# A change to a kernel

A Trainium2 kernel in raw Bass. Each change is traced through the code before it is run; then its result is given, and at the end why.

## The inputs

From the reference program:

~~~python
kernel_name = 'mk_gnn_ffn_d1_gnn_r16_0cce89'
~~~

The reference program's inputs, by name, type and shape:

~~~text
x: float32 [3125, 256]
src: int32 [103125]
dst: int32 [103125]
edge_weight1: float32 [103125, 1]
L0_gnn_mW1: float32 [513, 256]
L0_gnn_mb1: float32 [256]
L0_gnn_ln_g: float32 [256]
L0_gnn_ln_b: float32 [256]
L0_gnn_mW2: float32 [256, 256]
L0_gnn_mb2: float32 [256]
L0_gnn_uW1: float32 [512, 256]
L0_gnn_ub1: float32 [256]
L0_gnn_uW2: float32 [256, 256]
L0_gnn_ub2: float32 [256]
L0_ffn_attention_mask: float32 [8, 1, 1, 256]
L0_ffn_wr: float32 [256, 1]
L0_ffn_br: float32 [1]
L0_ffn_w1: float32 [256, 1024]
L0_ffn_b1: float32 [1024]
L0_ffn_w2: float32 [1024, 256]
L0_ffn_b2: float32 [256]
~~~

## The kernel

This version passes the check below. Parts that the changes do not touch are left out, as marked.

~~~python
from contextlib import ExitStack
import concourse.bass as bass
from concourse import mybir
F32 = mybir.dt.float32
BF16 = mybir.dt.bfloat16
I32 = mybir.dt.int32
I16 = mybir.dt.int16
F32R = mybir.dt.float32r
ALU = mybir.AluOpType
ACT = mybir.ActivationFunctionType
AX_X = mybir.AxisListType.X
P = 128
NODES, D = 3125, 256
EDGES = 103125
NB = 125
BLOCKS = NODES // NB
COLS = 13
SUPERS = 62
EC = SUPERS * COLS
FULL = P - 1
EVEN = FULL // 16 * 16
TAIL = EDGES - FULL * EC
# ... lines 23 to 44 stand in the diff
    mW2, mb2 = io["L0_gnn_mW2"], io["L0_gnn_mb2"]
    uW1, ub1, uW2, ub2 = io["L0_gnn_uW1"], io["L0_gnn_ub1"], io["L0_gnn_uW2"], io["L0_gnn_ub2"]
    wr, br, w1, b1 = io["L0_ffn_wr"], io["L0_ffn_br"], io["L0_ffn_w1"], io["L0_ffn_b1"]
    w2, b2, out = io["L0_ffn_w2"], io["L0_ffn_b2"], io["out"]
    b_table = nc.dram_tensor("b_table", (NODES, D), F32, kind="Internal").ap()
# ... lines 50 to 56 stand in the diff
    with ExitStack() as whole:
        def alloc(stack, name, shape, dt):
            return stack.enter_context(nc.sbuf_tensor(name, shape, dt))
        def semaphore(stack, name):
            return stack.enter_context(nc.semaphore(name))
        h_sb = alloc(whole, "h_sb", [NB, BLOCKS, D], F32)
        identf = alloc(whole, "identf", [P, P], F32)
        exph = alloc(whole, "exph", [P, BLOCKS], F32)
# ... lines 65 to 69 left out
        wts = (alloc(whole, "uw1", [P, 4, D], F32), alloc(whole, "uw2", [P, 2, D], F32),
               alloc(whole, "ub1c", [P, 2], F32), alloc(whole, "ub2b", [P, D], F32), alloc(whole, "wrb", [P, D], F32),
               alloc(whole, "brb", [P, 1], F32))
        edge_mem = ExitStack()
        a_sb = alloc(edge_mem, "a_sb", [P, BLOCKS, 2, D], F32R)
        w2g = alloc(edge_mem, "w2g", [P, 2, D], F32)
        identb = alloc(edge_mem, "identb", [P, P], BF16)
        iota_n = alloc(edge_mem, "iota_n", [P, P], BF16)
        rec = alloc(edge_mem, "rec", [P, TILES, 8], BF16)
        rec_flat = rec[:, :, :].rearrange("p t w -> p (t w)")
# ... lines 80 to 86 stand in the diff
            def sem(name):
                return semaphore(ctx, name)
            a_mem = a_sb[:, :, :, :].rearrange("p b n d -> p (b n d)")
            src_i = a_mem[:, 0:EC].bitcast(I32)
            dst_i = a_mem[:, EC:2 * EC].bitcast(I32)
# ... lines 92 to 113 left out
            upto, jump = lists[:, 2 * BLOCKS:3 * BLOCKS, :], lists[:, 3 * BLOCKS:, :]
            recT = agg_all[:, 0:TG * P * 4].bitcast(BF16).rearrange("p (g r w) -> p g r w", g=TG, w=8)
            we8 = sb("we8", [P, SUPERS, BLOCKS + 1], BF16)
            sm = sb("sm", [P, 2, 2, BLOCKS + 1], F32)
            fresh_b = sb("fresh_b", [P, 2, BLOCKS + 1], F32)
            rows_b = sb("rows_b", [P, 4, BLOCKS], F32)
            dsum = sb("dsum", [P, SUPERS], F32)
# ... lines 121 to 130 stand in the diff
            tri = sb("tri", [P, P], BF16)
            onesb = sb("onesb", [P, P], BF16)
# ... lines 133 to 149 left out
            psX = ctx.enter_context(nc.psum_tensor("psX", [P, 512], F32))
            psV = ctx.enter_context(nc.psum_tensor("psV", [P, 512], F32))
            psK = ctx.enter_context(nc.psum_tensor("psK", [P, 6, 512], F32))
# ... lines 153 to 209 left out
            s_recT = [sem(f"s_recT{g}") for g in range(TG)]
            s_rx = sem("s_rx")
            s_locc = sem("s_locc")
            s_ewc = sem("s_ewc")
# ... lines 214 to 219 stand in the diff
            @block.sync
            def _(sp):
# ... lines 222 to 224 left out
                sp.dma_start(src_i[FULL:P, 0:TAIL], src[FULL * EC:EDGES].rearrange("(p t) -> p t", p=1)).then_inc(s_src, 16)
                sp.dma_start(w_last[WP:P, :], mW1[2 * D:2 * D + 1, :].broadcast_to([P - WP, D])).then_inc(s_last, 16)
# ... lines 227 to 236 left out
                sp.dma_start(rec_d[0:TILES * P, :].rearrange("(p t) w -> p (t w)", p=P),
                             rec[:, 0:TILES, :].rearrange("p t w -> p (t w)")).then_inc(s_zeroed, 16)
# ... lines 239 to 241 left out
                sp.wait_ge(s_scat, 16 * SUPERS)
# ... lines 243 to 253 left out
                sp.wait_ge(s_rows_out, 32 * TG)
# ... lines 255 to 259 left out
            def _(act):
# ... lines 261 to 266 left out
                act.dma_start(ew_f[FULL:P, 0:TAIL], ew[FULL * EC:EDGES, :].rearrange("(p t) a -> p (t a)", p=1)).then_inc(s_edges, 16)
                act.dma_start(dst_i[FULL:P, 0:TAIL], dst[FULL * EC:EDGES].rearrange("(p t) -> p t", p=1)).then_inc(s_edges, 16)
                def cast(i):
                    if i == 1:
                        act.wait_ge(s_edges, 96)
                        nc.scalar.activation(vals[:, :, 1], ew_f[:, :], ACT.Copy).then_inc(s_cast, 1)
                        nc.scalar.activation(g3[:, :], dst_i[:, :], ACT.Copy).then_inc(s_cast, 1)
# ... lines 274 to 276 left out
                    elif i == 6:
                        act.wait_ge(s_planes, 1)
                        nc.scalar.activation(vals[:, :, 2], g1[:, :], ACT.Copy).then_inc(s_cast, 1)
                    elif i == 10:
                        act.wait_ge(s_planes, 3)
                        nc.scalar.activation(vals[:, :, 4], g4[:, :], ACT.Copy).then_inc(s_cast, 1)
                    elif i == 14:
                        act.wait_ge(s_planes, 4)
                        nc.scalar.activation(vals[:, :, 3], g2[:, :], ACT.Copy).then_inc(s_cast, 1)
                for i in range(SUPERS // 2):
                    act.wait_ge(s_totp, i + 1)
                    nc.scalar.activation(tot[:, :, 2 * i:2 * i + 2].rearrange("p b s -> p s b"),
                                         psX[:, 0:2 * BLOCKS].rearrange("p (s b) -> p s b", s=2), ACT.Copy).then_inc(s_tot, 1)
# ... lines 290 to 296 left out
                def weight_rows(b):
                    nc.scalar.activation(a_sb[WP:P, b, :, :], w_parts[WP:P, :, :], ACT.Copy).then_inc(s_wrows, 1)
                def ab_rows(b):
                    act.wait_ge(s_ab, b + 1)
                    act.wait_ge(s_wrows, b + 1)
                    nc.scalar.activation(a_sb[0:NB, b, 0, :], psA[0:NB, 0:D], ACT.Copy).then_inc(s_hi, 1)
                    if b >= 2:
                        act.wait_ge(s_bst[b % 2], 16 * (b // 2))
                    nc.scalar.activation(b_out[:, b % 2, :], psB[0:NB, 0:D], ACT.Copy).then_inc(s_bo, 1)
                def turned(b):
# ... lines 307 to 309 left out
                    nc.scalar.activation(hT[:, b % 2, :, 0:NB], psX[:, 0:2 * P].rearrange(
                        "p (k n) -> p k n", k=2)[:, :, 0:NB], ACT.Copy).then_inc(s_hT, 1)
                def window(s):
# ... lines 313 to 315 left out
                    nc.scalar.activation(recw[:, s % 4, :, 0:PLANES], psK[:, s % 3, 0:PLANES * WIN].rearrange(
                        "p (n w) -> p w n", n=PLANES), ACT.Copy).then_inc(s_recw, 1)
# ... lines 318 to 323 left out
                for s in range(SUPERS):
# ... lines 325 to 333 left out
                    if s == 2 * BLOCKS + 2:
                        act.wait_ge(s_row, 1)
# ... lines 336 to 345 stand in the diff
                    nc.scalar.activation(ew_c[0:n, g, :, :], recT[0:n, g, :, 1:4].rearrange("t r n -> t n r"),
                                         ACT.Copy).then_inc(s_ewc, 1)
                act.wait_ge(s_tbl, 16)
                act.wait_ge(s_rows_in, 16)
            @block.gpsimd
            def _(pool):
# ... lines 352 to 361 left out
                pool.affine_select(out=tri[:, :], in_=onesb[:, :], compare_op=ALU.is_gt, fill=0.0, base=0,
                                   pattern=[[1, P]], channel_multiplier=-1).then_inc(s_pool, 1)
# ... lines 364 to 369 left out
                pool.memset(identf[:, :], 0.0).then_inc(s_pool, 1)
                pool.memset(exph[:, :], -0.5).then_inc(s_pool, 1)
                pool.wait_ge(s_pool, 10)
                pool.affine_select(out=identf[:, :], in_=identf[:, :], compare_op=ALU.not_equal, fill=1.0, base=0,
                                   pattern=[[-1, P]], channel_multiplier=1).then_inc(s_pool, 1)
                pool.wait_ge(s_pool, 11)
                pool.tensor_copy(identb[:, :], identf[:, :]).then_inc(s_pool, 1)
                pool.memset(to_all[:, :], 1.0).then_inc(s_pool, 1)
                pool.wait_ge(s_pool, 13)
                pool.affine_select(out=to_all[:, :], in_=to_all[:, :], compare_op=ALU.is_gt, fill=0.0, base=-(P - 2),
                                   pattern=[[0, P]], channel_multiplier=1).then_inc(s_to_all, 1)
                pool.iota(node_col[:, :], pattern=[[0, 1]], base=1, channel_multiplier=1,
                          allow_small_or_imprecise_dtypes=True).then_inc(s_to_all, 1)
                pool.memset(recw[:, :, :, :], 0.0).then_inc(s_pool, 1)
                pool.iota(k8[:, :], pattern=[[0, 1]], base=0, channel_multiplier=1,
# ... lines 385 to 394 stand in the diff
                    if i == 3:
                        pool.wait_ge(s_cast, 1)
                        pool.tensor_tensor(g1[:, :], ew_f[:, :], vals[:, :, 1], ALU.subtract).then_inc(s_planes, 1)
                    elif i == 5:
                        pool.wait_ge(s_cast, 3)
                        pool.tensor_scalar(g4[:, :], g4[:, :], MAGIC, None, ALU.add).then_inc(s_planes, 1)
                    elif i == 7:
                        pool.wait_ge(s_planes, 2)
                        pool.tensor_scalar(g4[:, :], g4[:, :], -MAGIC, None, ALU.add).then_inc(s_planes, 1)
# ... lines 404 to 406 left out
                    elif i == 15:
                        pool.wait_ge(s_cast, 5)
                        pool.tensor_scalar(g4[:, :], g4[:, :], -64.0, None, ALU.mult).then_inc(s_planes, 1)
# ... lines 410 to 445 left out
                pool.affine_select(out=vals[:, TAIL:EC, 0], in_=vals[:, TAIL:EC, 0], compare_op=ALU.is_gt, fill=0.0,
                                   base=FULL, pattern=[[0, EC - TAIL]], channel_multiplier=-1).then_inc(s_planes, 1)
                pool.wait_ge(s_upto, 1)
                pool.tensor_tensor(upto[:, :, :], upto[:, :, :], tot[:, :, :], ALU.subtract).then_inc(s_jump, 1)
                pool.wait_ge(s_jump, 1)
                pool.wait_ge(s_base, 1)
                pool.tensor_tensor(upto[:, :, :], upto[:, :, :], fresh[:, :, :], ALU.subtract).then_inc(s_jump, 1)
                pool.wait_ge(s_jump, 2)
                pool.tensor_tensor(upto[:, :, :], upto[:, :, :],
                                   rows_b[:, 3, :].unsqueeze(2).broadcast_to([P, BLOCKS, SUPERS]), ALU.add).then_inc(s_jump, 1)
# ... lines 456 to 458 left out
                pool.tensor_copy(jump[:, 0, :], upto[:, 0, :]).then_inc(s_jump, 1)
                pool.tensor_scalar(jump[:, BLOCKS, :], upto[:, BLOCKS - 1, :], -1.0, None, ALU.mult).then_inc(s_jump, 1)
# ... lines 461 to 471 left out
            def _(pe):
# ... lines 473 to 475 left out
                def totals(i):
# ... lines 477 to 479 left out
                    for t in range(0, COLS, 4):
                        mm = pe.matmul(psX[:, 0:2 * BLOCKS].rearrange("p (h b) -> p h b", h=2), onesb[:, :],
                                       four[:, i % 2, :, t, :], start=(t == 0), stop=(t == COLS - 1))
                    mm.then_inc(s_totp, 1)
                def count(i):
                    if i >= 3:
                        pe.wait_ge(s_sel, i - 2)
                    for h in range(2):
                        to = bank(2 * i + h)
                        pe.matmul(to[:, :, :], tri[:, :], eq[:, i % EQR, h, 1:COLS + 1, :], start=True, stop=False)
                        for d in range(1, COLS, 4):
                            mm = pe.matmul(to[:, d:COLS, :], onesb[:, :], four[:, i % 2, h, 0:COLS - d, :],
                                           start=False, stop=False)
                    mm.then_inc(s_cnt, 1)
                def bases(i):
                    pe.wait_ge(s_we, i + 1)
                    for h in range(2):
                        s = 2 * i + h
                        mm = pe.matmul(bank(s)[:, :, :], onesb[:, :],
# ... lines 499 to 512 left out
                for k in range(2):
                    mm = pe.matmul(psC[0:1, 0:D], bcol[:, k:k + 1], w2raw[:, k, :], start=(k == 0), stop=(k == 1))
                mm.then_inc(s_c, 1)
                def turn(b):
# ... lines 517 to 519 left out
                    for k in range(2):
                        mm = pe.transpose(psX[:, k * P:k * P + NB], h_sb[:, b, k * P:(k + 1) * P],
                                          identf[0:NB, 0:NB])
                    mm.then_inc(s_hx, 1)
                def tables(b):
# ... lines 525 to 528 left out
                    for n, to in enumerate((psA, psB)):
                        for k in range(2):
                            mm = pe.matmul(to[0:NB, 0:D], hT[:, b % 2, k, 0:NB], wij[:, k, n * D:(n + 1) * D],
# ... lines 532 to 535 left out
                def route(s):
# ... lines 537 to 539 left out
                    for t in range(COLS):
                        mm = pe.matmul(psK[:, s % 3, 0:PLANES * WIN], or_[:, s % 2, t, :],
# ... lines 542 to 558 left out
                for g in range(TG):
# ... lines 560 to 563 left out
                    for k, plane in enumerate((0, 4, 5)):
                        mm = pe.transpose(psR[:, g % 2, k, 0:n], recT[0:n, g, :, plane], identb[0:n, 0:n])
                    mm.then_inc(s_rx, 1)
            @block.vector
            def _(dve):
                links = [0]
                def link(ins):
                    links[0] += 1
                    ins.then_inc(s_dve, 1)
                    dve.wait_ge(s_dve, links[0])
# ... lines 574 to 591 left out
                def starts(i):
# ... lines 593 to 597 left out
                    V.tensor_tensor_scan(we8[:, 2 * i:2 * i + 2, :].rearrange("p s b -> p (s b)"),
                                         fresh_v,
                                         sm[:, 1, :, :].rearrange("p s b -> p (s b)"), 0.0, ALU.mult, ALU.add).then_inc(s_we, 1)
                    dve.wait_ge(s_we, i + 1)
                def select(i):
                    dve.wait_ge(s_rank, i + 1)
                    k, c = 2 * (i % 3), 2 * COLS
                    V.tensor_tensor(prod[:, :, :].rearrange("p (h t) b -> p h (t b)", h=2),
                                    psK[:, k:k + 2, 0:COLS * BLOCKS],
                                    eq[:, i % EQR, :, 1:COLS + 1, :].rearrange("p h t b -> p h (t b)"),
                                    ALU.mult).then_inc(s_sel, 1)
# ... lines 609 to 632 left out
                V.scalar_tensor_tensor(out=neg[:, :], in0=mv[:, :, 0], scalar=-1.0, in1=rstd[:, :], op0=ALU.mult,
                                       op1=ALU.mult).then_inc(s_rstd1, 1)
                V.tensor_scalar(f1[:, :], f1[:, :], 1.0, None, ALU.add).then_inc(s_f1, 1)
                dve.wait_ge(s_f1, 1)
                V.scalar_tensor_tensor(out=vals[:, :, 0], in0=blk[:, :], scalar=-float(NB), in1=f1[:, :], op0=ALU.mult,
                                       op1=ALU.add).then_inc(s_loc, 1)
                link(V.tensor_scalar(f2[:, :], place[:, :], -(WIN / 2 - 0.5), MAGIC_W, ALU.add, ALU.add))
                link(V.tensor_scalar(f2[:, :], f2[:, :], -MAGIC_W, None, ALU.add))
                link(V.tensor_scalar(r_all[:, :], f2[:, :], 1.0 / WIN, None, ALU.mult))
                link(V.tensor_tensor(q_all[:, :], place[:, :], f2[:, :], ALU.subtract))
                def flat(ap):
# ... lines 644 to 650 stand in the diff
                def targets():
                    dve.wait_ge(s_pool, 19)
                    dve.wait_ge(s_jump, 7)
                    link(V.scalar_tensor_tensor(out=jump[:, :, :], in0=we8[:, :, :].rearrange("p s b -> p b s"),
                                                scalar=k8[:, 0:1], in1=jump[:, :, :], op0=ALU.is_le, op1=ALU.mult))
                    link(V.tensor_reduce(dsum[:, :], jump[:, :, :].rearrange("p b s -> p s b"), AX_X, ALU.add))
                    V.tensor_scalar(dest[:, :], dsum[:, :], k16[:, 0:1], None, ALU.add).then_inc(s_dest, 1)
                def windows(s):
# ... lines 659 to 670 left out
                    V.tensor_tensor(oqv[:, s % 2, :, :, :],
                                    oq.unsqueeze(2).broadcast_to([P, COLS, PLANES, WIN]),
                                    vals[:, own, :].unsqueeze(3).broadcast_to([P, COLS, PLANES, WIN]),
                                    ALU.mult).then_inc(s_or, 1)
                def low(b):
                    dve.wait_ge(s_hi, b + 1)
                    dve.wait_ge(s_wrows, b + 1)
# ... lines 678 to 685 stand in the diff
                    windows(s)
                    b = s // 2
                    if s % 2 and b < BLOCKS:
                        low(b)
                    if s == 4:
                        targets()
                    if s == 2:
                        dve.wait_ge(s_weights, 16 * 7)
                        for k in range(2):
                            V.tensor_scalar(w2g[:, k, :], w2raw[:, k, :], gcol[:, k:k + 1], None, ALU.mult).then_inc(s_w2g, 1)
# ... lines 696 to 712 left out
        with ExitStack() as ctx:
            def sb(name, shape, dt):
                return alloc(ctx, name, shape, dt)
            def sem(name):
                return semaphore(ctx, name)
# ... lines 718 to 720 left out
            ohf = sb("ohf", [P, 2, 2, NB], F32R)
            g_rows = sb("g_rows", [P, RING, 2, D], F32)
            act1 = sb("act1", [P, RING, 2, D], F32)
            normed = sb("normed", [P, 2, 2, D], F32)
            nT = sb("nT", [P, 2, 2, 2, P], F32)
            high = sb("high", [P, 2, 2, D], F32R)
            low = sb("low", [P, 2, 2, D], F32R)
# ... lines 728 to 731 left out
            rstd_e = sb("rstd_e", [P, 2, 6], F32)
            shift = sb("shift", [P, 2, 6], F32)
# ... lines 734 to 742 stand in the diff
            s_plus_h = sem("s_plus_h")
            s_plus_ub = sem("s_plus_ub")
            s_one = sem("s_one")
            s_gather = [sem(f"s_gather{j}") for j in range(RING)]
# ... lines 747 to 759 left out
            s_nT = sem("s_nT")
# ... lines 761 to 764 left out
            s_ohf = sem("s_ohf")
            s_sum = sem("s_sum")
            s_agg = sem("s_agg")
# ... lines 768 to 770 left out
            def need(eng, sm_, value):
                if not isinstance(value, int) or value > 0:
                    eng.wait_ge(sm_, value)
            def has(t, lag):
                return not isinstance(t, int) or 0 <= t - lag < PAIRS
# ... lines 776 to 778 left out
            def draining(body):
# ... lines 780 to 782 left out
            def _(sp):
                def body(d):
                    for h in range(2):
                        first = d * RING + h * (RING // 2)
                        if not has(first, 0):
                            continue
                        own = bass.ds(2 * first, RING)
                        if not isinstance(d, int):
                            for k in range(h * (RING // 2), (h + 1) * (RING // 2)):
                                sp.wait_ge(s_gather[k], 32 * d)
                            sp.dma_start(idx_ring[:, h, :], idx_all[:, own]).then_inc(s_idx_in[h], 16)
                        need(sp, s_first, first - RING // 2)
                        sp.dma_start(loc_rows[:, h, :, :].rearrange("p t e -> p (t e)"),
                                     loc_d[own, :].rearrange("(a t) e -> a (t e)", a=1).broadcast_to([NB, RING * P])).then_inc(
                            s_loc_in[h], 16)
                        sp.dma_start(ohT[NB:P, h * (RING // 2):(h + 1) * (RING // 2), :, :].bitcast(F32).rearrange(
                            "k t n e -> k (t n) e"), ew_d[own, :, :].rearrange("t k e -> k t e")).then_inc(s_ew_in[h], 16)
# ... lines 800 to 802 left out
                draining(body)
            @block.gpsimd
            def _(pool):
# ... lines 806 to 810 left out
                def slot(t, d, j):
                    if has(t, 0):
                        need(pool, s_act1, t - RING + 1)
                        if not isinstance(d, int) and j % 3 == 0:
                            pool.wait_ge(s_idx_in[j // 3], 16 * (d - PEEL + 1))
                        pool.sem_inc(s_apart_pool, 1)
                        for n in range(2):
                            which = idx_all[:, 2 * t + n:2 * t + n + 1] if isinstance(d, int) else \
                                idx_ring[:, j // 3, 2 * (j % 3) + n:2 * (j % 3) + n + 1]
                            pool.indirect_dma_start(
                                g_rows[:, j, n, :], None, b_table[:, :],
                                bass.IndirectOffsetOnAxis(ap=which, axis=0)).then_inc(s_gather[j], 16)
                    if j % 3 == 0 and has(t, 9):
                        root(d, j)
                def body(d):
                    for j in range(RING):
                        slot(d * RING + j, d, j)
                        if isinstance(d, int) and d == 0 and j == RING - 1:
                            pool.memset(normed[:, :, :, D - 1:D], 1.0).then_inc(s_one, 1)
                            pool.memset(agg_all[:, :], 0.0).then_inc(s_clear, 1)
# ... lines 831 to 833 left out
                draining(body)
# ... lines 835 to 839 left out
                for g in range(BLOCKS // 5):
                    own = slice(5 * g, 5 * g + 5)
                    pool.wait_ge(s_plus_h, g + 1)
                    pool.tensor_tensor(x_sb[:, own, :], x_sb[:, own, :],
                                       wts[3][0:NB, :].unsqueeze(1).broadcast_to([NB, 5, D]), ALU.add).then_inc(s_plus_ub, 1)
            @block.scalar
            def _(act):
                def slot(t, d, j):
                    if has(t, 10):
                        g = (j - 10) // 3
                        act.wait_ge(s_rstd, 2 * d + g + 1)
                        need(act, s_nx, t - 11)
                        for n in range(2):
                            k = 2 * ((j - 10) % 3) + n
                            ins = nc.scalar.activation(normed[:, j % 2, n, 0:D - 1], act1[:, (j - 10) % RING, n, 0:D - 1],
                                                       ACT.Identity, scale=rstd_e[:, g % 2, k:k + 1],
                                                       bias=shift[:, g % 2, k:k + 1])
                        ins.then_inc(s_norm, 1)
                    if has(t, 13):
                        act.wait_ge(s_second, t - 12)
                        need(act, s_sum, t - 14)
                        nc.scalar.activation(high[:, (j - 13) % 2, :, :], ps2[:, (j - 13) % 2, :, :], ACT.Silu).then_inc(s_high, 1)
                    if has(t, 4):
                        act.wait_ge(s_hid, t - 3)
                        need(act, s_norm, t - 9)
                        nc.scalar.activation(act1[:, (j - 4) % RING, :, :], g_rows[:, (j - 4) % RING, :, :],
                                             ACT.Silu).then_inc(s_act1, 1)
                    if has(t, 13):
                        act.wait_ge(s_high, t - 12)
                        nc.scalar.activation(ps2[:, (j - 13) % 2, :, :], ps2[:, (j - 13) % 2, :, :], ACT.Silu).then_inc(s_msg, 1)
# ... lines 870 to 876 stand in the diff
                def bc(v):
                    return v.rearrange("(a n) -> a n", a=1)
                todo = [(wts[0][:, :, :], uW1.rearrange("(k p) n -> p k n", p=P)),
                        (wts[1][:, :, :], uW2.rearrange("(k p) n -> p k n", p=P)),
                        (wts[2][:, :], ub1.rearrange("(k p) -> p k", p=P)),
                        (wts[3][:, :], bc(ub2).broadcast_to([P, D])),
                        (wts[4][:, :], wr.rearrange("n a -> a n").broadcast_to([P, D])),
# ... lines 884 to 888 left out
                with act.Fori(PEEL, DG) as d:
                    body(d)
                draining(body)
                act.wait_ge(s_late, 16 * len(todo))
# ... lines 893 to 906 stand in the diff
                        if k % 3 == 0:
# ... lines 908 to 915 stand in the diff
                                               start=(part == 0), stop=(part == 1))
                        mm.then_inc(s_first, 1)
                    if has(t, 14):
# ... lines 919 to 937 stand in the diff
                        pe.wait_ge(s_nT, t - 11)
                        need(pe, s_low, t - 13)
                        for n in range(2):
                            for q in range(2):
                                mm = pe.matmul(ps2[:, k, n, :], nT[:, k, n, q, :], w2g[:, q, :],
                                               start=(q == 0), stop=(q == 1))
                        mm.then_inc(s_second, 1)
                def body(d):
                    prepare(d)
                    for j in range(RING):
                        slot(d * RING + j, d, j)
                filling(body)
                with pe.Fori(PEEL, DG) as d:
                    body(d)
                draining(body)
# ... lines 953 to 973 stand in the diff
                    g, par = (2 * d - 2, 0) if j < 3 else (2 * d - 1, 1)
                    m0, m1 = stat[:, par, :, 0, 1], stat[:, par, :, 1, 1]
                    q0, q1 = stat[:, par, :, 0, 2], stat[:, par, :, 1, 2]
                    done = g * 5
                    if n == 1:
                        dve.wait_ge(s_bn, 3 * g + 3)
                        need(dve, s_norm, 3 * g - 3)
                        need(dve, s_rstd, g)
                        V.tensor_tensor(delta[:, :], m0, m1, ALU.subtract).then_inc(s_var, 1)
                    elif n == 2:
                        V.tensor_tensor(mean2, m0, m1, ALU.add).then_inc(s_var, 1)
                    elif n == 3:
                        V.scalar_tensor_tensor(out=moment, in0=q0, scalar=D * LN_EPS, in1=q1, op0=ALU.add,
                                               op1=ALU.add).then_inc(s_var, 1)
                    elif n == 4:
                        dve.wait_ge(s_var, done + 1)
                        V.scalar_tensor_tensor(out=square[:, :], in0=delta[:, :], scalar=0.25, in1=delta[:, :], op0=ALU.mult,
                                               op1=ALU.mult).then_inc(s_var, 1)
                    else:
                        dve.wait_ge(s_var, done + 4)
                        V.scalar_tensor_tensor(out=var_e[:, par, :], in0=moment, scalar=1.0 / D, in1=square[:, :], op0=ALU.mult,
                                               op1=ALU.add).then_inc(s_var, 1)
                def shifts(t, d, j):
                    if not has(t, 9) or j % 3:
                        return
                    g, par = (2 * d - 3, 1) if j < 3 else (2 * d - 2, 0)
# ... lines 1000 to 1017 stand in the diff
                            dve.wait_ge(s_loc_in[k // 3], 16 * (d + 1 if j >= 1 else d))
# ... lines 1019 to 1029 stand in the diff
                        dve.wait_ge(s_gather[k], 32 * (d + 1 if j >= 2 else d))
                        V.tensor_tensor(g_rows[:, k, :, :], psH[:, j % 2, :, :], g_rows[:, k, :, :],
                                        ALU.add).then_inc(s_hid, 1)
                    if has(t, 4):
                        q = (j - 4) % RING
                        dve.wait_ge(s_act1, t - 3)
                        for n in range(2):
                            ins = V.bn_stats(stat[:, q // 3, 2 * (q % 3) + n, :, :].rearrange("p h w -> p (h w)"),
                                             act1[:, q, n, :])
                        ins.then_inc(s_bn, 1)
                    if has(t, 13):
# ... lines 1041 to 1055 stand in the diff
                alloc(whole, "w2s", [P, HC, D], F32), alloc(whole, "b2b", [P, D], F32))
        node_phase(nc, io, x_v, out_v, x_sb, h_sb, agg, identf, exph, score_d, wts)
def node_phase(nc, io, x_v, out_v, x_sb, h_sb, agg, identf, exph, score_d, wts):
    w1, b1, w2, b2 = io["L0_ffn_w1"], io["L0_ffn_b1"], io["L0_ffn_w2"], io["L0_ffn_b2"]
    with ExitStack() as ctx:
        def sb(name, shape, dt):
            return ctx.enter_context(nc.sbuf_tensor(name, shape, dt))
        def sem(name):
            return ctx.enter_context(nc.semaphore(name))
        def bank(name):
            return ctx.enter_context(nc.psum_tensor(name, [P, 512], F32))
# ... lines 1067 to 1070 left out
        CUT = (0, 320, GN)
# ... lines 1072 to 1114 left out
        s_sum = sem("s_sum_n")
# ... lines 1116 to 1137 left out
        def _(pool):
# ... lines 1139 to 1141 left out
            pool.affine_select(out=tri[:, :], in_=tri[:, :], compare_op=ALU.is_gt, fill=0.0, base=0,
                               pattern=[[-1, NB]], channel_multiplier=1).then_inc(s_con, 1)
# ... lines 1144 to 1197 left out
        def _(pe):
            def turn(g):
                for k in range(GB):
# ... lines 1201 to 1203 left out
                    for q in range(4):
                        from_ = (h_sb, agg)[q // 2]
                        mm = pe.transpose(psX[b % 2][:, q * P:q * P + NB], from_[:, b, (q % 2) * P:(q % 2 + 1) * P],
                                          identf[0:NB, 0:NB])
                    mm.then_inc(s_fx, 1)
            def first(g):
                pe.wait_ge(s_fT, g * GB + GB)
                for f in range(2):
                    for n in range(2):
# ... lines 1213 to 1215 left out
                        for q in range(4):
                            mm = pe.matmul(psU[o % 2][:, 0:CUT[n + 1] - CUT[n]], uw1[:, q, f * P:(f + 1) * P],
                                           fT[:, q, CUT[n]:CUT[n + 1]], start=(q == 0), stop=(q == 3))
                        mm.then_inc(s_u, 1)
            def second(g):
                pe.wait_ge(s_u1, g * 4 + 4)
                for k in range(GB):
# ... lines 1223 to 1225 left out
                    for q in range(2):
                        mm = pe.matmul(psY[b % 2][0:NB, 0:D], u1[:, q, k * NB:(k + 1) * NB], uw2[:, q, :],
# ... lines 1228 to 1236 left out
            def turn2(g):
                pe.wait_ge(s_x2, g + 1)
                for k in range(GB):
# ... lines 1240 to 1242 left out
                    for q in range(2):
                        mm = pe.transpose(psX[b % 2][:, q * P:q * P + NB], h_sb[:, b, q * P:(q + 1) * P], identf[0:NB, 0:NB])
                    mm.then_inc(s_gx, 1)
            def first2(g):
                pe.wait_ge(s_x2T, g * GB + GB)
                for hc in range(HC):
                    for n in range(2):
# ... lines 1250 to 1252 left out
                        for q in range(2):
                            mm = pe.matmul(psU[o % 2][:, 0:CUT[n + 1] - CUT[n]], w1s[:, q, hc * P:(hc + 1) * P],
                                           x2T[:, q, CUT[n]:CUT[n + 1]], start=(q == 0), stop=(q == 1))
                        mm.then_inc(s_f, 1)
            def second2(g):
                pe.wait_ge(s_g, (g + 1) * 2 * HC)
                for k in range(GB):
# ... lines 1260 to 1262 left out
                    for hc in range(HC):
                        mm = pe.matmul(psY[b % 2][0:NB, 0:D], gT[:, hc, k * NB:(k + 1) * NB], w2s[:, hc, :],
# ... lines 1265 to 1275 left out
        def _(dve):
# ... lines 1277 to 1308 left out
            def link(ins):
                links[0] += 1
                ins.then_inc(s_rank, 1)
                dve.wait_ge(s_rank, links[0])
# ... lines 1313 to 1316 left out
            for b in range(BLOCKS):
                lo, hi = b * NB, (b + 1) * NB
# ... lines 1319 to 1336 left out
            for b in range(BLOCKS):
                dve.wait_ge(s_bias, b + 1)
                dve.wait_ge(s_Y, b + 1)
                ins = V.scalar_tensor_tensor(out=x_sb[:, b, :], in0=agg[:, b, :], scalar=coef[:, b:b + 1],
# ... lines 1341 to 1360 left out
~~~

## The check

Each version is built for the chip and then run in the instruction-level simulator with its race detector on. The run must end, and the outputs must be finite and agree with the reference within bounds. A version can fail by a data race, a semaphore race, a deadlock, NaN or inf, wrong values, a read of memory that it has not written, or a refusal by the build. The simulator fills memory that was never written with NaN and refuses most reads of bytes that still belong to an earlier tile. The race detector takes semaphore waits and drains, with what follows from them, as order. Queue order serves between TensorE's matmuls and transposes, except in the row-tile case below; on another engine it does not order a compute instruction's write after an earlier compute instruction's read, whatever the distance. It also counts as data races, when nothing orders them, two engines on one PSUM bank and 32-partition quadrant, reads included; two matmuls from different row tiles of one tiling mode into one bank and quadrant; and two Pool instructions in which different Q7 cores both read or both write the same 16 partitions, the cores being counted from each operand's start partition. A wait on an engine's compute instruction covers its earlier compute instructions. Most reads of SBUF or PSUM bytes last written under another tensor's name are refused, padding included.

## Change 1, to the kernel above

~~~diff
--- before.py
+++ after.py
@@ -23,22 +23,24 @@
 WIN = 16
 PLANES = 6
 RING = 6
-TILES = (EDGES + BLOCKS * (WIN - 1 + P - 1)) // P
-TILES += TILES % 2
-PAIRS = TILES // 2
+PAIRS = (EDGES + BLOCKS * (WIN - 1 + 2 * P - 1)) // (2 * P)
+TILES = 2 * PAIRS
+PG = -(-PAIRS // P)
 TG = -(-TILES // P)
 ROWS = TILES * P + P * WIN + P
 DG = PAIRS // RING
 EQR = 4
 LAST = 15
 PEEL = 3
+SPAN = 4
 H = 1024
 HC = H // P
 TOPK = int(0.5 * NODES) - 1
 LN_EPS = 1e-5
 MAGIC = 12582912.0
+assert (DG - PEEL) % SPAN == 0 and PAIRS % 3 == 0
 assert NODES == NB * BLOCKS and 0 < TAIL <= EC and (COLS * P + BLOCKS * (WIN - 1)) // WIN <= P
-MAGIC_W, MAGIC_P = MAGIC * WIN, MAGIC * P
+MAGIC_W, MAGIC_P = MAGIC * WIN, MAGIC * 2 * P
 def build(nc, io):
     x, src, dst, ew = io["x"], io["src"], io["dst"], io["edge_weight1"]
     mW1, mb1, ln_g, ln_b = io["L0_gnn_mW1"], io["L0_gnn_mb1"], io["L0_gnn_ln_g"], io["L0_gnn_ln_b"]
@@ -50,7 +52,7 @@
     rec_d = nc.dram_tensor("rec_d", (ROWS, 8), BF16, kind="Internal").ap()
     loc_d = nc.dram_tensor("loc_d", (TG * P, P), BF16, kind="Internal").ap()
     ew_d = nc.dram_tensor("ew_d", (TG * P, 3, P), F32, kind="Internal").ap()
-    tile_block_d = nc.dram_tensor("tile_block_d", (TG, P), I32, kind="Internal").ap()
+    pair_block_d = nc.dram_tensor("pair_block_d", (PG, P), I32, kind="Internal").ap()
     score_d = nc.dram_tensor("score_d", (BLOCKS, NB), F32, kind="Internal").ap()
     x_v = x.rearrange("(b p) d -> p b d", p=NB)
     out_v = out.rearrange("(b p) d -> p b d", p=NB)
@@ -80,7 +82,7 @@
         loc_e = rec_flat[:, 0:TILES]
         idx_all = rec_flat[:, TILES:3 * TILES].bitcast(I32)
         node_col = alloc(edge_mem, "node_col", [P, 1], F32)
-        tile_block = alloc(edge_mem, "tile_block", [1, TG * P], I32)
+        pair_block = alloc(edge_mem, "pair_block", [1, PG * P], I32)
         with ExitStack() as ctx:
             def sb(name, shape, dt):
                 return alloc(ctx, name, shape, dt)
@@ -121,10 +123,10 @@
             dest = sb("dest", [P, SUPERS], I32)
             k8 = sb("k8", [P, 1], F32)
             k16 = sb("k16", [P, 1], F32)
-            tid = sb("tid", [P, TG], F32)
-            tb_c = sb("tb_c", [P, TG, BLOCKS], F32)
-            tb_f = sb("tb_f", [P, TG], F32)
-            tb_i = sb("tb_i", [P, TG], I32)
+            tid = sb("tid", [P, PG], F32)
+            tb_c = sb("tb_c", [P, PG, BLOCKS], F32)
+            tb_f = sb("tb_f", [P, PG], F32)
+            tb_i = sb("tb_i", [P, PG], I32)
             or_ = sb("or_", [P, 2, COLS, P], BF16)
             oqv = sb("oqv", [P, 2, COLS, PLANES, WIN], BF16)
             recw = sb("recw", [P, 4, WIN, 8], BF16)
@@ -214,6 +216,7 @@
             s_rows_out = sem("s_rows_out")
             s_rec = sem("s_rec")
             s_tb = sem("s_tb")
+            s_tid = sem("s_tid")
             s_tbd = sem("s_tbd")
             s_tbl = sem("s_tbl")
             block = ctx.enter_context(nc.Block())
@@ -336,10 +339,10 @@
                         act.wait_ge(s_centred, 2)
                         act.dma_start(w2g[P - 1:P, 1, :], rowf[0:1, :]).then_inc(s_rows_in, 16)
                         act.wait_ge(s_tb, 1)
-                        act.dma_start(tile_block_d.rearrange("g p -> p g"), tb_i[:, :],
+                        act.dma_start(pair_block_d.rearrange("g p -> p g"), tb_i[:, :],
                                       allow_slow_non_contiguous=True).then_inc(s_tbd, 16)
                         act.wait_ge(s_tbd, 16)
-                        act.dma_start(tile_block[:, :], tile_block_d.rearrange("(a g) p -> a (g p)", a=1)).then_inc(s_tbl, 16)
+                        act.dma_start(pair_block[:, :], pair_block_d.rearrange("(a g) p -> a (g p)", a=1)).then_inc(s_tbl, 16)
                 for g in range(TG):
                     n = min(P, TILES - g * P)
                     act.wait_ge(s_recT[g], 16)
@@ -385,10 +388,11 @@
                           allow_small_or_imprecise_dtypes=True).then_inc(s_pool, 1)
                 pool.iota(k16[:, :], pattern=[[0, 1]], base=0, channel_multiplier=WIN,
                           allow_small_or_imprecise_dtypes=True).then_inc(s_pool, 1)
-                pool.iota(tid[:, :], pattern=[[P * P, TG]], base=0, channel_multiplier=P,
+                pool.iota(tid[:, :], pattern=[[P * P, PG]], base=0, channel_multiplier=P,
                           allow_small_or_imprecise_dtypes=True).then_inc(s_pool, 1)
                 pool.memset(onesf[:, :], 1.0).then_inc(s_pool, 1)
                 pool.wait_ge(s_pool, 18)
+                pool.tensor_scalar(tid[:, :], tid[:, :], 2.0, None, ALU.mult).then_inc(s_tid, 1)
                 pool.tensor_scalar(k8[:, :], k8[:, :], 0.125, None, ALU.mult).then_inc(s_pool, 1)
                 pool.memset(rec[:, :, :], 0.0).then_inc(s_zero, 1)
                 def plane(i):
@@ -644,7 +648,7 @@
                     return ap.rearrange("p b s -> p (b s)")
                 link(V.tensor_tensor_scan(flat(upto[:, :, :]), flat(fresh[:, :, :]), flat(tot[:, :, :]), 0.0,
                                           ALU.mult, ALU.add))
-                link(V.tensor_scalar(rows_b[:, 0, :], upto[:, :, SUPERS - 1], WIN - 1 + P / 2 - 0.75, MAGIC_P, ALU.add, ALU.add))
+                link(V.tensor_scalar(rows_b[:, 0, :], upto[:, :, SUPERS - 1], WIN - 1 + P - 0.75, MAGIC_P, ALU.add, ALU.add))
                 link(V.tensor_scalar(rows_b[:, 1, :], rows_b[:, 0, :], -MAGIC_P, None, ALU.add))
                 link(V.tensor_tensor_scan(rows_b[:, 2, :], rows_b[:, 1, :], rows_b[:, 1, :], 0.0, ALU.add, ALU.bypass))
                 V.tensor_tensor(rows_b[:, 3, :], rows_b[:, 2, :], rows_b[:, 1, :], ALU.subtract).then_inc(s_upto, 1)
@@ -678,8 +682,9 @@
                     V.tensor_tensor(a_sb[0:NB, b, 1, :], psA[0:NB, 0:D], a_sb[0:NB, b, 0, :],
                                     ALU.subtract).then_inc(s_abf, 1)
                 windows(0)
-                link(V.tensor_tensor(tb_c[:, :, :], rows_b[:, 2, :].unsqueeze(1).broadcast_to([P, TG, BLOCKS]),
-                                     tid[:, :].unsqueeze(2).broadcast_to([P, TG, BLOCKS]), ALU.is_le))
+                dve.wait_ge(s_tid, 1)
+                link(V.tensor_tensor(tb_c[:, :, :], rows_b[:, 2, :].unsqueeze(1).broadcast_to([P, PG, BLOCKS]),
+                                     tid[:, :].unsqueeze(2).broadcast_to([P, PG, BLOCKS]), ALU.is_le))
                 link(V.tensor_reduce(tb_f[:, :], tb_c[:, :, :], AX_X, ALU.add))
                 V.tensor_scalar(tb_i[:, :], tb_f[:, :], BLOCKS - 1.0, None, ALU.min).then_inc(s_tb, 1)
                 for s in range(1, SUPERS):
@@ -734,9 +739,9 @@
             small = ctx.enter_context(nc.psum_tensor("small", [P, 512], F32))
             nodes, mean2, moment = small[:, 0:NB], small[:, P:P + 6], small[:, P + 6:P + 12]
             psH = ctx.enter_context(nc.psum_tensor("psH", [P, 2, 2, D], F32))
-            psM = ctx.enter_context(nc.psum_tensor("psM", [P, 2, 2, P], F32))
+            psM = ctx.enter_context(nc.psum_tensor("psM", [P, 2, 2, 2, P], F32))
             ps2 = ctx.enter_context(nc.psum_tensor("ps2", [P, 2, 2, D], F32))
-            psG = ctx.enter_context(nc.psum_tensor("psG", [P, 2, 2, D], F32))
+            psG = ctx.enter_context(nc.psum_tensor("psG", [P, 2, D], F32))
             s_idx_in = [sem("s_idx_in0"), sem("s_idx_in1")]
             s_clear = sem("s_clear")
             s_xin = sem("s_xin")
@@ -870,7 +875,7 @@
                     if has(t, 11):
                         act.wait_ge(s_nx, t - 10)
                         need(act, s_second, t - 12)
-                        nc.scalar.activation(nT[:, (j - 11) % 2, :, :, :], psM[:, :, :, :], ACT.Copy).then_inc(s_nT, 1)
+                        nc.scalar.activation(nT[:, (j - 11) % 2, :, :, :], psM[:, (j - 11) % 2, :, :, :], ACT.Copy).then_inc(s_nT, 1)
                 def body(d):
                     for j in range(RING):
                         slot(d * RING + j, d, j)
@@ -893,14 +898,14 @@
                 act.wait_ge(s_xin, 16)
             @block.tensor
             def _(pe):
-                regs = [pe.alloc_register(f"pe_block{n}") for n in range(2 * RING)]
+                regs = [pe.alloc_register(f"pe_block{n}") for n in range(RING)]
                 def prepare(d):
-                    lo = d * 2 * RING - 4
-                    n0, n1 = 0, 2 * RING
+                    lo = d * RING - 2
+                    n0, n1 = 0, RING
                     if isinstance(lo, int):
-                        n0, n1 = max(-lo, 0), min(n1, TILES - lo)
+                        n0, n1 = max(-lo, 0), min(n1, PAIRS - lo)
                     if n1 > n0:
-                        pe.reg_load(regs[n0:n1], tile_block[0:1, bass.ds(lo + n0, n1 - n0)])
+                        pe.reg_load(regs[n0:n1], pair_block[0:1, bass.ds(lo + n0, n1 - n0)])
                 def slot(t, d, j):
                     if has(t, 2):
                         k = (j - 2) % RING
@@ -908,8 +913,8 @@
                             pe.wait_ge(s_ew_in[k // 3], 16 * (d + 1 if j >= 2 else d))
                         pe.wait_ge(s_ohT, t - 1)
                         need(pe, s_hid, t - 3)
+                        b = pe.snap(regs[j], min_val=0, max_val=BLOCKS - 1)
                         for n in range(2):
-                            b = pe.snap(regs[2 * j + n], min_val=0, max_val=BLOCKS - 1)
                             for part in range(2):
                                 rows = a_sb[:, bass.ds(b, 1), part, :].rearrange("p a n -> p (a n)")
                                 mm = pe.matmul(psH[:, j % 2, n, :], ohT[:, k, n, :], rows,
@@ -919,19 +924,19 @@
                         k = (j - 14) % 2
                         pe.wait_ge(s_low, t - 13)
                         pe.wait_ge(s_ohf, t - 13)
-                        need(pe, s_agg, 2 * t - 30)
+                        need(pe, s_agg, t - 15)
                         for n in range(2):
-                            pe.matmul(psG[0:NB, k, n, :], ohf[:, k, n, :], high[:, k, n, :], start=True, stop=False)
-                            mm = pe.matmul(psG[0:NB, k, n, :], ohf[:, k, n, :], low[:, k, n, :], start=False, stop=True)
+                            pe.matmul(psG[0:NB, k, :], ohf[:, k, n, :], high[:, k, n, :], start=(n == 0), stop=False)
+                            mm = pe.matmul(psG[0:NB, k, :], ohf[:, k, n, :], low[:, k, n, :], start=False, stop=(n == 1))
                         mm.then_inc(s_sum, 1)
                     if has(t, 11):
                         if isinstance(t, int) and t == 11:
                             pe.wait_ge(s_one, 1)
                         pe.wait_ge(s_norm, t - 10)
-                        need(pe, s_nT, t - 11)
+                        need(pe, s_nT, t - 12)
                         for n in range(2):
                             for q in range(2):
-                                mm = pe.transpose(psM[:, n, q, :], normed[:, (j - 11) % 2, n, q * P:(q + 1) * P], identf[:, :])
+                                mm = pe.transpose(psM[:, (j - 11) % 2, n, q, :], normed[:, (j - 11) % 2, n, q * P:(q + 1) * P], identf[:, :])
                         mm.then_inc(s_nx, 1)
                     if has(t, 12):
                         k = (j - 12) % 2
@@ -953,21 +958,20 @@
             @block.vector
             def _(dve):
                 V = nc.vector
-                regs = [dve.alloc_register(f"dve_block{n}") for n in range(2 * RING)]
-                def prepare(d):
-                    lo = d * 2 * RING - 2 * LAST
-                    n0, n1 = 0, 2 * RING
+                regs = [dve.alloc_register(f"dve_block{n}") for n in range(SPAN * RING)]
+                def prepare(d, bodies):
+                    lo = d * RING - LAST
+                    n0, n1 = 0, bodies * RING
                     if isinstance(lo, int):
-                        n0, n1 = max(-lo, 0), min(n1, TILES - lo)
+                        n0, n1 = max(-lo, 0), min(n1, PAIRS - lo)
                     if n1 > n0:
-                        dve.reg_load(regs[n0:n1], tile_block[0:1, bass.ds(lo + n0, n1 - n0)])
-                def add(t, j, n):
-                    b = dve.snap(regs[2 * j + n], min_val=0, max_val=BLOCKS - 1)
+                        dve.reg_load(regs[n0:n1], pair_block[0:1, bass.ds(lo + n0, n1 - n0)])
+                def add(t, j, i):
+                    b = dve.snap(regs[i * RING + j], min_val=0, max_val=BLOCKS - 1)
                     room = agg[:, bass.ds(b, 1), :].rearrange("p a n -> p (a n)")
-                    if n == 0:
-                        dve.wait_ge(s_sum, t - LAST + 1)
-                    need(dve, s_agg, 2 * (t - LAST) + n)
-                    V.tensor_tensor(room, psG[0:NB, (j - LAST) % 2, n, :], room, ALU.add).then_inc(s_agg, 1)
+                    dve.wait_ge(s_sum, t - LAST + 1)
+                    need(dve, s_agg, t - LAST)
+                    V.tensor_tensor(room, psG[0:NB, (j - LAST) % 2, :], room, ALU.add).then_inc(s_agg, 1)
                 def variance(t, d, j, n):
                     if not has(t, 7) or j % 3 != 1:
                         return
@@ -1000,18 +1004,14 @@
                     dve.wait_ge(s_root, g + 1)
                     V.scalar_tensor_tensor(out=shift[:, par, :], in0=mean2, scalar=-0.5, in1=rstd_e[:, par, :],
                                            op0=ALU.mult, op1=ALU.mult).then_inc(s_rstd, 1)
-                def slot(t, d, j):
+                def slot(t, d, j, i):
                     if isinstance(t, int) and t == LAST:
                         dve.wait_ge(s_clear, 1)
-                    shifts(t, d, j)
                     if has(t, LAST):
-                        add(t, j, 0)
+                        add(t, j, i)
                     variance(t, d, j, 1)
                     variance(t, d, j, 2)
                     variance(t, d, j, 3)
-                    if has(t, LAST):
-                        add(t, j, 1)
-                    variance(t, d, j, 4)
                     if has(t, 1):
                         k = (j - 1) % RING
                         if k % 3 == 0:
@@ -1019,11 +1019,13 @@
                         need(dve, s_first, t - RING)
                         V.tensor_scalar(ohT[0:NB, k, :, :].rearrange("p n e -> p (n e)"), loc_rows[:, k // 3, k % 3, :],
                                         node_col[0:NB, 0:1], None, ALU.is_equal).then_inc(s_ohT, 1)
-                    variance(t, d, j, 5)
+                    variance(t, d, j, 4)
                     if has(t, 13):
                         V.tensor_tensor(ohf[:, (j - 13) % 2, :, :], nodes.unsqueeze(1).broadcast_to([P, 2, NB]),
                                         loc_e[:, bass.ds(2 * t - 26, 2)].unsqueeze(2).broadcast_to([P, 2, NB]),
                                         ALU.is_equal).then_inc(s_ohf, 1)
+                    variance(t, d, j, 5)
+                    shifts(t, d, j)
                     if has(t, 2):
                         k = (j - 2) % RING
                         dve.wait_ge(s_first, t - 1)
@@ -1041,15 +1043,18 @@
                         dve.wait_ge(s_msg, t - 12)
                         V.tensor_tensor(low[:, (j - 13) % 2, :, :], ps2[:, (j - 13) % 2, :, :], high[:, (j - 13) % 2, :, :],
                                         ALU.subtract).then_inc(s_low, 1)
+                def bodies(d, count):
+                    prepare(d, count)
+                    for i in range(count):
+                        for j in range(RING):
+                            slot((d + i) * RING + j, d + i, j, i)
                 def body(d):
-                    prepare(d)
-                    for j in range(RING):
-                        slot(d * RING + j, d, j)
+                    bodies(d, 1)
                 V.tensor_copy(nodes, iota_n[:, 1:NB + 1]).then_inc(s_nodes, 1)
                 dve.wait_ge(s_nodes, 1)
                 filling(body)
-                with dve.Fori(PEEL, DG) as d:
-                    body(d)
+                with dve.Fori(0, (DG - PEEL) // SPAN) as e:
+                    bodies(e * SPAN + PEEL, SPAN)
                 draining(body)
         edge_mem.close()
         wts += (alloc(whole, "w1s", [P, 2, H], F32), alloc(whole, "b1c", [P, HC], F32),
~~~

### Trace

1. The hunks in order.
- Constants: `PAIRS` comes first, `TILES = 2 * PAIRS`; new `PG`, `SPAN = 4`, an assert; `MAGIC_P` doubles.
- `tile_block_d`, `tile_block`, `tid`, `tb_c`, `tb_f`, `tb_i` are sized by `PG`; two are renamed `pair_block*`.
- New semaphore `s_tid`; ScalarE DMAs use the new names.
- GpSimd: `tid` iota over `PG`, then `tid *= 2`, incrementing `s_tid`.
- VectorE: `rows_b[:, 0, :]` rounds to 256; `tb_c` waits on `s_tid`.
- PSUM: `psM` gains a slot dim, `psG` loses its `n` dim.
- ScalarE `nT` copy reads `psM[:, (j - 11) % 2]`.
- TensorE: one register per pair; the `psG` group spans both `n`; waits `s_agg >= t - 15`, `s_nT >= t - 12`.
- VectorE: 24 registers, one `add` per pair, `variance` 4 and 5 and `shifts` move; the loop runs 4 bodies per trip.

2. Constants. Old: (103125 + 25·142) // 128 = 833, made even 834, `PAIRS` 417, `DG` 69, `TG` 7. New: (103125 + 25·270) // 256 = 109875 // 256 = 429, `TILES` 858, `PG` 4, `TG` 7, `DG` = 429 // 6 = 71. (71 − 3) % 4 = 0 and 429 % 3 = 0, so the assert holds. 71·6 = 426 leaves three pairs for `draining`; the old 69·6 = 414 also left three. `rec` grows by 24·16 = 384 bytes per partition while the `tb_*` tiles shrink; the SBUF total cannot be formed from the printed lines.

3. Rounding. `MAGIC_P` = 1.5·2^31, where the fp32 step is 256. The sum u + 142.25 is rounded to the nearest 256. u = 241: 383.25 gives 256, and u + 15 = 256 fits. u = 242: 384.25 gives 512. So each block holds ceil((u + 15)/256)·256 ≤ u + 270 rows, which is the bound behind `PAIRS`. Both tiles of a pair thus belong to one block.

4. `tid`. The iota gives 128·(128g + p); doubled it is 256·(128g + p), the first row of pair 128g + p, at most 130816, exact in fp32. Is the iota finished before the multiply? The `memset` of `identf` and `exph` bring `s_pool` to 10, `affine_select` 11, `identb` 12, `to_all` 13, `recw` 14, `k8` 15, `k16` 16, `tid` 17, `onesf` 18. `pool.wait_ge(s_pool, 18)` precedes the multiply and covers it. The `k8` multiply stays number 19, matching `dve.wait_ge(s_pool, 19)`. `dve.wait_ge(s_tid, 1)` orders the VectorE read. `pair_block` has 512 entries, all written from `tb_i`; loads stop at `PAIRS - lo`.

5. PSUM banks. `small` 1, `psH` 2·2·256·4 = 4096 bytes = 2, `psM` 2·2·2·128·4 = 4096 = 2, `ps2` 2, `psG` 2·256·4 = 2048 = 1. Total 8 banks, so it fits. Before, `psG` was 4096 bytes and each slot `k` filled its own bank.

6. `psM`. Each slot is 2048 bytes, one bank, since every earlier tensor is a whole number of banks. Pair p = t − 11 waits `s_nT >= p - 1`, so the copies of pairs 0..p−2 are done, and p−2 last used this slot. ScalarE may still read pair p−1, in the other bank. `act.wait_ge(s_nx, t - 10)` orders the read after the write. The `normed` guard `need(act, s_nx, t - 11)` is unchanged. This suspicion closes.

7. `psG` data. For p = t − 14, `start=(n == 0)` opens one group of four matmuls into `psG[0:NB, k, :]`, summing both tiles, which step 3 allows. The Trainium skill, "PSUM — Partial Sum Buffer", states that a first matmul clears the written-bits of the whole bank but leaves data. TensorE matmuls run in program order, so the group in the other half is complete before the next start, and no partial sum is lost.

8. `psG` ordering. Slot 0 is bytes 0–1023, slot 1 bytes 1024–2047 of one bank, partitions 0–124, all four quadrants. Does anything keep the write of pair p apart from the VectorE read of pair p−1? TensorE waits `need(pe, s_agg, t - 15)`, that is `s_agg >= p - 1`; `s_agg` now counts one per pair, so the adds of pairs 0..p−2 are done.
- t = 14, p = 0: no wait, writes slot 0, `s_sum` = 1.
- VectorE slot 15: `add` of pair 0 waits `s_sum >= 1` and reads slot 0.
- TensorE slot 15, p = 1: `need` value 0, no wait on `s_agg`; it writes slot 1.
The other waits are `pe.wait_ge(s_low, t - 13)` and `pe.wait_ge(s_ohf, t - 13)`, both 2 at t = 15. On VectorE `ohf` and `low` of pair t − 13 are issued in slot t, so the second increments come from slot 14 (pair 1), before `add` of pair 0 at the head of slot 15. Earlier in TensorE slot 15: `s_ohT >= 14` comes from VectorE slot 14 (pair t − 1 = 13), and `s_hid >= 12` from slot 13. None reaches slot 15.
The reverse direction: `add` of pair 0 waits only `s_sum >= 1`, not 2.
Middle trip t = 200: TensorE writes pair 186, slot 0, after `s_agg >= 185` (pairs 0..184); VectorE slot 200 reads pair 185, slot 1, unordered. The last, p = 428 at t = 442, overlaps the add of pair 427 likewise. The same skill page warns that different addresses in one bank and quadrant still collide, and the detector counts this as a data race. The old layout gave the slots separate banks under the same lag; the new one loses that.

9. Moved VectorE work. `shifts` at j % 3 == 0 now ends later in its slot and still reads `mean2` before `variance` 2 of the next slot rewrites it. What orders that rewrite? `variance` 1 runs first and waits `need(dve, s_rstd, g)`: at j = 1, g = 2d − 2 needs group 2d − 3, done by `shifts` at j = 0, whose increment makes `s_rstd` = 2d − 2. It closes. `variance` 4 waits `done + 1`, 5 waits `done + 4`, order kept. `need(dve, s_agg, t - LAST)` orders successive adds into `agg`. `s_root` needs GpSimd's `root`, whose lines are left out.

10. Registers. VectorE loads 24 per trip; the last trip e = 16 has d = 67, `lo` = 387, entries 387..410, in range; `regs[i * RING + j]` holds pair t − 15. TensorE `lo = d * RING - 2` matches lag 2. The Trainium skill does not say how many registers an engine has or how many one load may fill, so a refusal here cannot be shown; loop offsets such as `e * SPAN + PEEL` are new expressions with the same uncertainty.

11. Weighing. A build refusal over registers would come first but is only possible. The unordered TensorE write and VectorE read on the single `psG` bank follows from printed waits and arises from t = 15 on every schedule. The forecast is a PSUM bank data race.

Verdict before the run: it fails with a data race (chance of passing: 6 in 100).

### Result

The version failed with a data race.

~~~text
PsumBankConflict: PSUM bank conflict (core 0): PE WRITE(psG) and the earlier DVE READ(psG) both use PSUM bank 7, partitions 0-31, and nothing orders them: the earlier instruction is DVE instruction #578 and engine PE is only synchronized with DVE instructions through #577.
Prior Instruction I-6219 : DVE TensorTensor out=[dt.float32@agg_set:R[DVE_tmp_6224][[6400, 125], [1, 256]]] in=[dt.float32@psG_set:[[512, 125], [1, 256]], dt.float32@agg_set:R[DVE_tmp_6224][[6400, 125], [1, 256]]] op=AluOpType.add  update:S[s_agg]++1
Current Instruction I-5294 :  PE Matmult wait:S[s_ohf]>=2 out=[dt.float32@psG_set+256:[[512, 125], [1, 256]]] in=[dt.float32r@high_set+512:[[1024, 128], [1, 256]], dt.float32r@ohf_set+250:[[500, 128], [1, 125]]] start_tensor_calc=True stop_tensor_calc=False tile_size=(128, 128) tile_position=(0, 0) 
~~~

## Trying a fix

Step 8 found it. The PE Matmult writing `psG_set+256` after `s_ohf` 2 is pair 1; DVE #578 is the `add` of pair 0, and PE is ordered only through #577. The one-bank `psG`, with `need(pe, s_agg, t - 15)` keeping the old lag, set it off. All eight banks are used, so the wait must cover pair t - 15's add.

~~~diff
--- before.py
+++ after.py
@@ -925,5 +925,5 @@
                         pe.wait_ge(s_low, t - 13)
                         pe.wait_ge(s_ohf, t - 13)
-                        need(pe, s_agg, t - 15)
+                        need(pe, s_agg, t - 14)
                         for n in range(2):
                             pe.matmul(psG[0:NB, k, :], ohf[:, k, n, :], high[:, k, n, :], start=(n == 0), stop=False)
~~~

Pair p now waits `s_agg >= p`, so every earlier read of the bank is done, while `s_sum` orders the add after its own group. A deadlock is the new risk: that add heads VectorE slot t and needs `s_sum` from TensorE slot t - 1; the printed waits before it also reach only slot t - 1, so no cycle shows. `psM` keeps separate banks. Left-out lines and a fault hidden behind the first remain the main risk. Chance of passing: 87 in 100.

The patched version passed the check.

The pass confirms that `s_agg >= t - 14` orders the bank and causes no deadlock in the simulator; the patched version was not run on a chip. It cures the fault, giving up the overlap of one pair's `psG` matmuls with the previous pair's add. "must" in the cause is too strong: eight banks are full because `psM` was doubled, so taking that back and padding `psG` is another place to mend.

## Why change 1 failed

The deciding rule is in the message and in the Trainium skill, "PSUM — Partial Sum Buffer": two engines must be ordered per bank and quadrant, even at different addresses. The original kernel allowed the same lag, but its `[P, 2, 2, D]` gave each `k` a bank.

A chip would be harmed whenever the two accesses overlap: that page reports `PSUM_COLLISION`, status 1004, and mostly wrong data for the reader (not run on a chip).

The trace in hindsight. Step 8 decided it, on the bank count of step 5. The doubt of step 10 is settled: the build accepted the 24 registers and `e * SPAN + PEEL`. Step 2 read three draining pairs and step 4 started its `s_pool` count at 10, a value that rests on left-out lines; step 9 left `root` open. The patched version keeps that code, which settles these for the simulator only. It also keeps the two-slot `psM` that step 6 cleared, and the complete run passed with it.

To carry over. When a change shrinks or reshapes a double-buffered PSUM tensor, compute each slot's byte offset against the 2 KiB bank. If two slots share a bank and quadrant, one engine's access to a slot and another engine's access to the neighbouring slot need an order, whichever comes first. A wait for the last use of the same slot does not give it.
